# A change to a kernel

A Trainium2 kernel in Tile for eight cores. Each change is traced through the code before it is run; then its result is given, and at the end why.

## The inputs

From the reference program:

~~~python
kernel_name = 'mk_seq_preln_d1_jaxref_r4_29c9e0'
_drawn_inputs = setup_float32
def setup_float32(seed: int=0):
    np.random.seed(seed)
    _w = jnp.asarray
    def _L0_attn_setup():
        import jax, jax.numpy as jnp
        import numpy as np
        NUM_HEADS = 16
        def _l2_normalize_complex(z):
            n = jnp.sqrt(jnp.sum(jnp.abs(z) ** 2, axis=-1, keepdims=True))
            return z / n
        key = jax.random.key(0)
        k1, k2, k3, k4 = jax.random.split(key, 4)
        B, S, D = (4, 1024, 512)
        scale = 1.0 / np.sqrt(D)
        return {'x': jax.random.normal(k1, (B, S, D), dtype=jnp.float32), 'W_q': jax.random.normal(k2, (D, D), dtype=jnp.float32) * scale, 'W_kv': jax.random.normal(k3, (D, D), dtype=jnp.float32) * scale, 'W_o': jax.random.normal(k4, (D, D), dtype=jnp.float32) * scale}
    _L0_attn_in = _L0_attn_setup()
    def _L0_ffn_setup():
        import jax, jax.numpy as jnp
        import numpy as np
        B, S, H, I = (1, 64, 512, 1536)
        def _quantized_matmul(x, w, scale):
            wq = w.astype(jnp.float8_e4m3fn).astype(x.dtype)
            y = jnp.einsum('bsi,io->bso', x, wq)
            return y * scale
        key = jax.random.key(0)
        ks = jax.random.split(key, 7)
        return {'x': jax.random.normal(ks[0], (B, S, H), dtype=jnp.float32), 'gate_w': jax.random.normal(ks[1], (H, I), dtype=jnp.float32) * 0.02, 'up_w': jax.random.normal(ks[2], (H, I), dtype=jnp.float32) * 0.02, 'down_w': jax.random.normal(ks[3], (I, H), dtype=jnp.float32) * 0.02, 'gate_scale': jax.random.uniform(ks[4], (I,), dtype=jnp.float32, minval=0.5, maxval=1.5), 'up_scale': jax.random.uniform(ks[5], (I,), dtype=jnp.float32, minval=0.5, maxval=1.5), 'down_scale': jax.random.uniform(ks[6], (H,), dtype=jnp.float32, minval=0.5, maxval=1.5)}
    _L0_ffn_in = _L0_ffn_setup()
    _d = {'L0_attn_x': _L0_attn_in['x'], 'L0_attn_W_q': _L0_attn_in['W_q'], 'L0_attn_W_kv': _L0_attn_in['W_kv'], 'L0_attn_W_o': _L0_attn_in['W_o'], 'L0_ffn_gate_w': _L0_ffn_in['gate_w'], 'L0_ffn_up_w': _L0_ffn_in['up_w'], 'L0_ffn_down_w': _L0_ffn_in['down_w'], 'L0_ffn_gate_scale': _L0_ffn_in['gate_scale'], 'L0_ffn_up_scale': _L0_ffn_in['up_scale'], 'L0_ffn_down_scale': _L0_ffn_in['down_scale']}
    _x0 = _d['L0_attn_x']
    _d['L0_attn_x'] = jax.random.normal(jax.random.fold_in(jax.random.key(0), 1), (4, 512, 512), dtype=_x0.dtype)
    del _x0
    return _d
def setup_float32(seed=0):
    import zlib
    import numpy as np
    out = dict(_drawn_inputs(seed))
    spreads = {}
    factors = {}
    for name, (base, spread) in spreads.items():
        noise = np.random.default_rng([zlib.crc32(name.encode()), seed]).standard_normal(out[name].shape)
        drawn = base * np.exp(spread * noise) if base else spread * noise
        out[name] = jnp.asarray(drawn.astype(out[name].dtype))
    for name, factor in factors.items():
        out[name] = (out[name] * factor).astype(out[name].dtype)
    return out
def setup_inputs():
    return {k: jnp.asarray(v).astype(jnp.bfloat16) for k, v in setup_float32(0).items()}
~~~

## The kernel

This version passes the check below.

~~~python
import numpy as np
from concourse import mybir
from concourse.libnrt import (
    PhysicalAddress,
    get_dma_mask_from_physical,
    logical_to_physical_core_id,
)
BF = mybir.dt.bfloat16
F32 = mybir.dt.float32
U16 = mybir.dt.uint16
I32 = mybir.dt.int32
ACTF = mybir.ActivationFunctionType
ALU = mybir.AluOpType
AB = ("core_a", "core_b")
ALL = ("core_a", "core_b", "hbm")
E20 = float(np.exp(20.0))
def input_shard_spec():
    return {
        "L0_attn_x": (AB, "hbm", None),
        "L0_attn_W_q": ("hbm", AB),
        "L0_attn_W_o": (ALL, None),
        "L0_ffn_gate_w": ("hbm", AB),
        "L0_ffn_up_w": ("hbm", AB),
        "L0_ffn_down_w": (AB, "hbm"),
        "L0_ffn_down_scale": ("hbm",),
        "L0_ffn_up_scale": (AB,),
    }
def _bf16(a):
    import ml_dtypes
    return np.ascontiguousarray(a.astype(ml_dtypes.bfloat16))
def _constants():
    n = np.arange(32)
    re = np.zeros((32, 16))
    im = np.zeros((32, 16))
    g_rr = np.zeros((16, 32))
    g_ii = np.zeros((16, 32))
    g_x = np.zeros((16, 32))
    alt = (-1.0) ** n
    re[:, 0] = 1 / np.sqrt(32)
    im[:, 0] = alt / np.sqrt(32)
    g_rr[0] = 1 / 32
    g_ii[0] = alt / 32
    for j in range(1, 16):
        c = np.cos(2 * np.pi * j * n / 32)
        s = np.sin(2 * np.pi * j * n / 32)
        re[:, j] = np.sqrt(2 / 32) * c
        im[:, j] = -np.sqrt(2 / 32) * s
        g_rr[j] = c / 32
        g_ii[j] = -c / 32
        g_x[j] = -s / 32
    fwd = np.zeros((128, 128))
    for h in range(4):
        for r, m in enumerate((re, im)):
            fwd[h * 32 : h * 32 + 32, r * 64 + h * 16 : r * 64 + h * 16 + 16] = m
    inv = np.zeros((128, 3, 128))
    for h in range(4):
        for half in range(2):
            r = slice(half * 64 + h * 16, half * 64 + h * 16 + 16)
            for t, g in enumerate((g_rr, g_ii, g_x)):
                inv[r, t, h * 32 : h * 32 + 32] = g
    ones = np.kron(np.eye(8), np.ones((16, 16)))
    return _bf16(np.concatenate([np.eye(128), fwd, ones, inv.reshape(128, 384), np.triu(np.ones((128, 128))), np.ones((128, 128))], axis=1))
def _phys(arm, rank):
    lg = arm.logical - arm.logical % 8 + rank
    return logical_to_physical_core_id(lg, arm.node_id_4 & 1, trn_type="TRN2")
def _mask(arm, src, dst):
    return get_dma_mask_from_physical(_phys(arm, src), _phys(arm, dst))
def _send(cc, arm, dst, out_ap, in_ap, sem):
    pa = PhysicalAddress.from_phys(_phys(arm, dst), node_id=arm.node_id_4)
    cc.remote_dma(
        out_ap,
        in_ap,
        remote_sem=sem,
        pid=pa.pnc,
        routing_id=pa.rid,
        dma_engine_mask=_mask(arm, arm.logical % 8, dst),
    )
def kernel(tc, ins, outs):
    nc = tc.nc
    x_d, wq_d, wkv_d, wo_d = (ins["L0_attn_" + k] for k in ("x", "W_q", "W_kv", "W_o"))
    gw_d, uw_d, dw_d = (ins["L0_ffn_" + k] for k in ("gate_w", "up_w", "down_w"))
    gs_d, us_d, ds_d = (ins["L0_ffn_" + k] for k in ("gate_scale", "up_scale", "down_scale"))
    out = outs[0]
    const_d = nc.inline_tensor(_constants(), name="const_tab")
    ET = mybir.EngineType
    with (
        tc.sbuf_pool(name="w", bufs=1) as wp,
        tc.sbuf_pool(name="work", bufs=2) as sp,
        tc.psum_pool(name="pt", bufs=2) as pt,
        tc.psum_pool(name="pa", bufs=4) as pa,
        tc.psum_pool(name="po", bufs=1) as po,
        tc.manual_schedule(engines={ET.PE, ET.Activation, ET.DVE, ET.SP, ET.Pool}),
    ):
        qall, oall = (wp.tile([128, 8, 256], BF, name=n) for n in ("qall", "oall"))
        gall = [wp.tile([128, 8, 256], BF, name=f"gall{j}") for j in range(3)]
        uall = [wp.tile([128, 8, 256], BF, name=f"uall{j}") for j in range(3)]
        dall = wp.tile([128, 8, 768], BF, name="dall")
        carry = wp.tile([128, 4], F32, name="carry")
        yall = [wp.tile([128, 8, w], BF, name=f"yall{i}") for i, w in enumerate((512, 256, 256))]
        x_sb = wp.tile([128, 2, 512], BF, name="x_sb")
        const = wp.tile([128, 1024], BF, name="const")
        raw = {k: wp.tile([128, 768], BF, name="raw_" + k) for k in "gud"}
        wraw = {"q": wp.tile([128, 2, 128], BF, name="w_q"), "o": wp.tile([64, 512], BF, name="w_o")}
        wkv_sb = wp.tile([128, 4, 512], BF, name="wkv_sb")
        dsc = wp.tile([128, 256], BF, name="dsc")
        scl = wp.tile([12, 128], BF, name="scl")
        ush = wp.tile([128, 3], F32, name="ush")
        ush_raw = wp.tile([128, 3], BF, name="ush_raw")
        ident, fwd, ones = const[:, 0:128], const[:, 128:256], const[:, 256:384]
        upper, rest = const[:, 768:896], const[:, 768:1024]
        inv = const[:, 384:768].rearrange("p (t n) -> p t n", t=3)
        nc.sync.dma_start(out=x_sb[:, 0, :], in_=x_d[0, 0:128, :])
        nc.scalar.dma_start(out=const[:, 0:256], in_=const_d[:, 0:256])
        nc.sync.dma_start(out=x_sb[:, 1, :], in_=x_d[0, 128:256, :])
        nc.gpsimd.dma_start(out=wraw["q"][:], in_=wq_d[:, :].rearrange("(c p) d -> p c d", p=128))
        for q, h in ((nc.scalar, 0), (nc.sync, 1)):
            w = slice(h * 256, h * 256 + 256)
            q.dma_start(out=wkv_sb[:, :, w], in_=wkv_d[:, w].rearrange("(c p) d -> p c d", p=128))
        nc.gpsimd.dma_start(out=wraw["o"][:], in_=wo_d[:, :])
        nc.sync.dma_start(out=const[:, 256:1024], in_=const_d[:, 256:1024])
        nc.sync.dma_start(out=raw["g"][:].rearrange("p (k i) -> p k i", k=2), in_=gw_d[:, :].rearrange("(k p) i -> p k i", p=128))
        nc.sync.dma_start(out=raw["u"][:].rearrange("p (k i) -> p k i", k=2), in_=uw_d[:, :].rearrange("(k p) i -> p k i", p=128))
        nc.scalar.preload_act_table_set("natural_log_exp_and_others")
        warm = wp.tile([128, 512], BF, name="warm")
        zero = wp.tile([128, 4], F32, name="zero")
        eps = wp.tile([128, 1], F32, name="eps")
        nc.vector.memset(warm[:], 0.0)
        nc.vector.memset(zero[:], 0.0)
        nc.vector.memset(eps[:], 1e-5)
        scaled_eps = wp.tile([128, 1], F32, name="scaled_eps")
        ten = wp.tile([128, 1], F32, name="ten")
        nc.vector.memset(scaled_eps[:], 1e-5 * E20)
        nc.vector.memset(ten[:], 10.0)
        mhalf = wp.tile([128, 1], F32, name="mhalf")
        nc.vector.memset(mhalf[:], -0.5)
        def warmup(n, pool=po, tag="o1"):
            ps = pool.tile([128, 512], F32, tag=tag, name="warm_ps")
            for k in range(n):
                nc.tensor.matmul(ps[:], lhsT=warm[:, 0:128], rhs=warm[:], start=k == 0, stop=k == n - 1)
        warmup(6)
        cc_cm = tc.collective(
            replica_groups=[list(range(8))],
            shared_outs=[qall[:], oall[:], dall[:], carry[:], *(t[:] for t in (*gall, *uall, *yall))],
            sems=11,
        )
        with cc_cm as cc:
            def gather(dst, src, i):
                inc = cc.remote_dma_broadcast_einops(
                    dst, src, remote_sem=cc.sems[i], repeat="R p f -> S p R f"
                )
                cc.wait_inc(cc.sems[i], inc, acquire=[dst])
            st = wp.tile([128, 2, 6], F32, name="st1")
            mv = wp.tile([128, 2, 2], F32, name="mv1")
            rs = wp.tile([128, 2], F32, name="rs1")
            xn = wp.tile([128, 2, 512], BF, name="xn1")
            xnT = wp.tile([128, 4, 256], BF, name="xnT")
            def stats(i):
                nc.vector.bn_stats(out=st[:, i, :], in_=x_sb[:, i, :])
                nc.vector.bn_aggr(out=mv[:, i, :], in_=st[:, i, :])
                nc.scalar.activation(out=rs[:, i : i + 1], in_=mv[:, i, 1:2], func=ACTF.Ln, bias=eps[:])
                nc.scalar.activation(out=rs[:, i : i + 1], in_=rs[:, i : i + 1], func=ACTF.Exp, scale=-0.5)
            def apply(i):
                nc.vector.tensor_scalar(
                    out=xn[:, i, :], in0=x_sb[:, i, :], scalar1=mv[:, i, 0:1], scalar2=rs[:, i : i + 1],
                    op0=ALU.subtract, op1=ALU.mult,
                )
            def turn(i):
                ps = pt.tile([128, 4, 128], BF, tag="tp", name="tp")
                for k in range(4):
                    nc.tensor.transpose(ps[:, k, :], xn[:, i, k * 128 : (k + 1) * 128], ident)
                return ps
            wsh = {k: wp.tile([128, 256], BF, name="wsh_" + k) for k in wraw}
            def prep(k, tag, evac):
                if k == "o":
                    ps = po.tile([128, 4, 64], BF, tag=tag, name="ps_wo")
                    for m in range(4):
                        nc.tensor.transpose(ps[:, m, :], wraw[k][:, m * 128 : (m + 1) * 128], ident[0:64, 0:64])
                else:
                    ps = po.tile([128, 2, 2, 64], F32, tag=tag, name="ps_w")
                    for c in range(2):
                        nc.tensor.matmul(
                            ps[:, :, c, :],
                            lhsT=wraw[k][:, c, :],
                            rhs=fwd.rearrange("p (r f) -> p r f", r=2),
                            start=True,
                            stop=True,
                        )
                evac(out=wsh[k][:], in_=ps[:].rearrange("p a b -> p (a b)" if k == "o" else "p r c f -> p (r c f)"))
            wkvT = wp.tile([128, 4, 512], BF, name="wkvT")
            def prep_kv(m, evac):
                ps = pa.tile([128, 2, 2, 2, 64], F32, tag="acc", name="ps_w")
                for c in range(4):
                    nc.tensor.matmul(
                        ps[:, c // 2, :, c % 2, :],
                        lhsT=wkv_sb[:, c, m * 128 : (m + 1) * 128],
                        rhs=fwd.rearrange("p (r f) -> p r f", r=2),
                        start=True,
                        stop=True,
                    )
                evac(out=wkvT[:, m, :], in_=ps[:].rearrange("p a b c d -> p (a b c d)"))
            stats(0)
            expo = wp.tile([128, 128], BF, name="expo")
            nc.vector.tensor_scalar(out=expo[:], in0=ident, scalar1=99.5, scalar2=-100.0, op0=ALU.mult, op1=ALU.add)
            prep("q", "o0", nc.scalar.copy)
            gather(qall[:], wsh["q"][:], 1)
            nc.gpsimd.dma_start(out=raw["d"][:].rearrange("p (j n) -> p j n", j=3), in_=dw_d[:, :].rearrange("(j p) n -> p j n", p=128))
            nc.gpsimd.dma_start(out=dsc[:], in_=ds_d[:].unsqueeze(0).to_broadcast([128, 256]))
            nc.gpsimd.dma_start(out=scl[:], in_=gs_d[:].rearrange("(c p) -> c p", p=128))
            nc.gpsimd.dma_start(out=ush_raw[:], in_=us_d[:].rearrange("(j p) -> p j", p=128))
            warmup(1)
            nc.vector.bn_stats(out=st[:, 1, :], in_=x_sb[:, 1, :])
            nc.vector.bn_aggr(out=mv[:, 1, :], in_=st[:, 1, :])
            apply(0)
            nc.scalar.activation(out=rs[:, 1:2], in_=mv[:, 1, 1:2], func=ACTF.Ln, bias=eps[:])
            nc.scalar.activation(out=rs[:, 1:2], in_=rs[:, 1:2], func=ACTF.Exp, scale=-0.5)
            prep_kv(0, nc.scalar.copy)
            t0 = turn(0)
            apply(1)
            nc.vector.tensor_copy(out=xnT[:, :, 0:128], in_=t0[:])
            prep_kv(1, nc.scalar.copy)
            t1 = turn(1)
            nc.vector.tensor_copy(out=xnT[:, :, 128:256], in_=t1[:])
            prep_kv(2, nc.scalar.copy)
            prep_kv(3, nc.vector.tensor_copy)
            prep("o", "o0", nc.scalar.copy)
            gather(oall[:], wsh["o"][:], 2)
            qt = {k: [wp.tile([128, 768], BF, name=n + k) for n in ("ex_", "mg_", "t_", "q_")] for k in "gud"}
            dus = wp.tile([128, 768], BF, name="dus")
            def down_scales(j):
                if j == 0:
                    nc.vector.tensor_copy(out=ush[:], in_=ush_raw[:])
                nc.vector.tensor_scalar(
                    out=dus[:, j * 256 : (j + 1) * 256], in0=dsc[:], scalar1=ush[:, j : j + 1], scalar2=None, op0=ALU.mult
                )
            def quantize(k, step):
                ex, mg, t, q = qt[k]
                eng = nc.vector if k == "g" else nc.gpsimd
                if step == 0:
                    nc.vector.tensor_scalar(
                        out=ex[:].bitcast(U16), in0=raw[k][:].bitcast(U16), scalar1=0x7F80, scalar2=None, op0=ALU.bitwise_and
                    )
                elif step == 1:
                    nc.vector.tensor_scalar(
                        out=mg[:], in0=ex[:], scalar1=2.0**-6, scalar2=24.0, op0=ALU.max, op1=ALU.mult
                    )
                elif step == 2:
                    eng.tensor_tensor(out=t[:], in0=raw[k][:], in1=mg[:], op=ALU.add)
                elif step == 3:
                    o, a, b = q[:], t[:], mg[:]
                    if k != "d":
                        o = o.rearrange("p (j k i) -> p j k i", j=3, k=2)
                        a, b = (v.rearrange("p (k j i) -> p j k i", j=3, k=2) for v in (a, b))
                    eng.tensor_tensor(out=o, in0=a, in1=b, op=ALU.subtract)
                else:
                    eng.tensor_tensor(out=q[:], in0=q[:], in1=dus[:], op=ALU.mult)
            def gather_gu(j):
                inc = 0
                for dst, k in ((gall, "g"), (uall, "u")):
                    inc += cc.remote_dma_broadcast_einops(
                        dst[j][:], qt[k][3][:, j * 256 : (j + 1) * 256], remote_sem=cc.sems[4 + j], repeat="R p f -> S p R f"
                    )
                cc.wait_inc(cc.sems[4 + j], inc, acquire=[gall[j][:], uall[j][:]])
            def project(kind, g, r, st, banks):
                ps = banks[2 * g + r][:]
                st[r] = ps
                for k in range(4):
                    f0 = g * 256 + r * 128
                    lhsT = wkvT[:, k, f0 : f0 + 128] if kind == "kv" else qall[:, 2 * k + g, r * 128 : (r + 1) * 128]
                    nc.tensor.matmul(ps, lhsT=lhsT, rhs=xnT[:, k, :], start=k == 0, stop=k == 3)
            def square(st, r):
                st["sq", r] = sp.tile([128, 256], BF, tag=f"sq{r}", name="sq")
                nc.scalar.activation(out=st["sq", r][:], in_=st[r], func=ACTF.Square)
            def norm_sum(st):
                st["pn"] = pn = pt.tile([128, 256], F32, tag="tp", name="pn")
                for r in range(2):
                    nc.tensor.matmul(pn[:], lhsT=ones, rhs=st["sq", r][:], start=r == 0, stop=r == 1)
            def norm_ln(st):
                st["ln"] = sp.tile([128, 256], F32, tag="ln", name="ln")
                nc.scalar.activation(out=st["ln"][:], in_=st["pn"][:], func=ACTF.Ln)
            def norm_exp(st):
                st["rn"] = sp.tile([128, 256], F32, tag="rn", name="rn")
                nc.scalar.activation(out=st["rn"][:], in_=st["ln"][:], func=ACTF.Exp, scale=-0.5)
            ka, kb, qa, qb = {}, {}, {}, {}
            tot = wp.tile([128, 4], F32, name="tot")
            kn = [wp.tile([128, 2, 256], BF, name=f"kn{g}") for g in range(2)]
            csum = [wp.tile([128, 2, 256], BF, name=f"cs{g}") for g in range(2)]
            cs = {(g, i): csum[g][:, :, i * 128 : (i + 1) * 128] for g in range(2) for i in range(2)}
            qn = [wp.tile([128, 2, 256], BF, name=f"qn{g}") for g in range(2)]
            def keys(g, kv):
                for r in range(2):
                    nc.vector.scalar_tensor_tensor(
                        out=kn[g][:, r, :], in0=kv[r], scalar=1.0, in1=kv["rn"][:],
                        op0=ALU.mult, op1=ALU.mult, accum_out=tot[:, 2 * g + r : 2 * g + r + 1],
                    )
            qraw = wp.tile([128, 2, 128], BF, name="qraw")
            def queries(g, qp, i):
                tk = slice(i * 128, (i + 1) * 128)
                for r in range(2):
                    nc.vector.tensor_tensor(out=qn[g][:, r, tk], in0=qp[r][:, tk], in1=qp["rn"][:, tk], op=ALU.mult)
            def copy_queries(g, qp, r):
                nc.scalar.copy(out=qraw[:, r, :], in_=qp[r][:, 128:256])
            def finish_queries(g, qp):
                nc.gpsimd.tensor_tensor(
                    out=qn[g][:, :, 128:256], in0=qraw[:],
                    in1=qp["rn"][:, 128:256].unsqueeze(1).to_broadcast([128, 2, 128]), op=ALU.mult,
                )
            def scan(g):
                for r in range(2):
                    n = kn[g][:, r, 0:128]
                    nc.vector.tensor_tensor_scan(
                        out=cs[g, 0][:, r, :], data0=n, data1=n, initial=0.0, op0=ALU.add, op1=ALU.bypass
                    )
            quantize("u", 0)
            quantize("g", 0)
            quantize("u", 1)
            quantize("g", 1)
            def bank(pool, tag):
                return pool.tile([128, 256], F32, tag=tag, name="ps_p")
            kbanks = [bank(pa, "acc") for _ in range(4)]
            project("kv", 0, 0, ka, kbanks)
            square(ka, 0)
            project("kv", 0, 1, ka, kbanks)
            square(ka, 1)
            project("kv", 1, 0, kb, kbanks)
            square(kb, 0)
            project("kv", 1, 1, kb, kbanks)
            square(kb, 1)
            norm_sum(ka)
            norm_ln(ka)
            qbanks = [bank(po, "o0"), bank(po, "o1")]
            norm_sum(kb)
            norm_exp(ka)
            norm_ln(kb)
            project("q", 0, 0, qa, qbanks)
            square(qa, 0)
            norm_exp(kb)
            project("q", 0, 1, qa, qbanks)
            square(qa, 1)
            quantize("u", 2)
            quantize("u", 3)
            quantize("g", 2)
            quantize("g", 3)
            quantize("d", 0)
            knT = [wp.tile([128, 2, 128], BF, name="knT0"), wp.tile([128, 2, 2, 128], BF, name="knT1")]
            base = wp.tile([128, 2], F32, name="base")
            def turn_keys():
                ps = pt.tile([128, 3, 128], BF, tag="tp", name="ps_kt")
                for r in range(2):
                    nc.tensor.transpose(ps[:, r, :], kn[0][:, r, 128:256], ident)
                nc.tensor.transpose(ps[:, 2, 0:12], scl[:], ident[0:12, 0:12])
                return ps
            def turn_both():
                ps = pt.tile([128, 2, 2, 128], BF, tag="tp", name="ps_kt")
                for r in range(2):
                    for i in range(2):
                        nc.tensor.transpose(ps[:, r, i, :], kn[1][:, r, i * 128 : (i + 1) * 128], ident)
                return ps
            def busy(n):
                for k in range(n):
                    nc.tensor.matmul(kbanks[2][:], lhsT=warm[:, 0:128], rhs=warm[:, 0:256], start=k == 0, stop=k == n - 1)
            keys(0, ka)
            keys(1, kb)
            qbanks += [bank(pa, "acc"), bank(pa, "acc")]
            project("q", 1, 0, qb, qbanks)
            square(qb, 0)
            norm_sum(qa)
            norm_ln(qa)
            norm_exp(qa)
            project("q", 1, 1, qb, qbanks)
            square(qb, 1)
            kt1 = turn_both()
            nc.scalar.copy(out=knT[1][:], in_=kt1[:])
            busy(2)
            norm_sum(qb)
            norm_ln(qb)
            busy(2)
            sums1 = pt.tile([128, 2, 256], F32, tag="tp", name="sums1")
            for r in range(2):
                nc.tensor.matmul(sums1[:, r, :], lhsT=knT[1][:, r, 0, :], rhs=rest, start=True, stop=False)
                nc.tensor.matmul(sums1[:, r, 128:256], lhsT=knT[1][:, r, 1, :], rhs=upper, start=False, stop=True)
            kt0 = turn_keys()
            def all_sums(r):
                nc.scalar.activation(out=csum[1][:, r, :], in_=sums1[:, r, :], func=ACTF.Identity, bias=carry[:, 2 + r : 3 + r])
            def later_sums(r):
                nc.vector.tensor_scalar(
                    out=cs[0, 1][:, r, :], in0=sums[:, r, :], scalar1=base[:, r : r + 1], scalar2=None, op0=ALU.add
                )
            for arm in tc.SwitchCoreId([ET.Pool]):
                r = arm.logical % 8
                if r % 2 == 0:
                    _send(cc, arm, r + 1, carry[:], tot[:], cc.sems[3])
                    _send(cc, arm, r, carry[:], zero[:], cc.sems[3])
                m = _mask(arm, r - r % 2, r)
                cc.wait_inc(cc.sems[3], bin(m).count("1"), acquire=[carry[:]])
            gather_gu(0)
            gather_gu(1)
            scan(0)
            quantize("d", 1)
            queries(0, qa, 0)
            queries(0, qa, 1)
            for r in range(2):
                c = cs[0, 0][:, r, :]
                nc.vector.tensor_scalar(out=c, in0=c, scalar1=carry[:, r : r + 1], scalar2=None, op0=ALU.add)
            norm_exp(qb)
            all_sums(0)
            all_sums(1)
            quantize("d", 2)
            nc.gpsimd.tensor_copy(out=base[:], in_=cs[0, 0][:, :, 127])
            scT = wp.tile([128, 12], F32, name="scT")
            vT = [wp.tile([128, 2, 2, 128], BF, name=f"vT{i}") for i in range(2)]
            x1 = [wp.tile([128, 512], F32, name=f"x1_{i}") for i in range(2)]
            xn2T = [wp.tile([128, 4, 128], BF, name=f"xn2T{i}") for i in range(2)]
            wos, prods, vps = [[], []], {}, {}
            def products(i, g, engs):
                tk = slice(i * 128, (i + 1) * 128)
                pr = sp.tile([128, 2, 2, 128], BF, tag=f"pr{g}", name="pr")
                for a in range(2):
                    engs[a].tensor_tensor(
                        out=pr[:, a, :, :], in0=cs[g, i], in1=qn[g][:, a, tk].unsqueeze(1).to_broadcast([128, 2, 128]),
                        op=ALU.mult,
                    )
                prods[i, g] = pr
            def inverse(i, g):
                pr = prods[i, g]
                vps[i, g] = [pa.tile([128, 128], F32, tag="acc", name="ps_v") for _ in range(2)]
                for n, (a, b, t) in enumerate(((0, 0, 0), (0, 1, 2), (1, 0, 2), (1, 1, 1))):
                    for h in range(2):
                        rows = slice(h * 64, h * 64 + 64)
                        nc.tensor.matmul(
                            vps[i, g][h][:], lhsT=inv[rows, t, :], rhs=pr[rows, a, b, :], start=n == 0, stop=n == 3
                        )
            def evacuate_values(i, g, engs):
                for h in range(2):
                    engs[h](out=vT[i][:, h, g, :], in_=vps[i, g][h][:])
            def start_out(i, pool, tags, residual):
                wos[i] = [pool.tile([128, 256], F32, tag=tag, name="ps_o") for tag in tags]
                if residual:
                    for half, ps in enumerate(wos[i]):
                        w = slice(half * 256, half * 256 + 256)
                        nc.tensor.matmul(ps[:], lhsT=ident, rhs=x_sb[:, i, w], start=True, stop=False)
            def project_out(i, g, first, last):
                for half, ps in enumerate(wos[i]):
                    for h in range(2):
                        nc.tensor.matmul(
                            ps[:].rearrange("p (r f) -> p r f", r=4),
                            lhsT=vT[i][:, h, g, :],
                            rhs=oall[:].rearrange("p r (m f) -> p r m f", m=4)[:, 4 * half : 4 * half + 4, 2 * g + h, :],
                            start=first and h == 0,
                            stop=last and h == 1,
                        )
            def tiny(name, dt=F32):
                return sp.tile([128, 1], dt, tag=name, name=name)
            def rows2(i, h):
                return x1[i][:, h * 256 : h * 256 + 256] if i else wos[i][h][:]
            def stats2(i):
                st, mv = sp.tile([128, 2, 6], F32, tag="st", name="st"), sp.tile([128, 2], F32, tag="mv", name="mv")
                y, nb = tiny("y"), tiny("nb")
                for h in range(2):
                    nc.vector.bn_stats(out=st[:, h, :], in_=rows2(i, h))
                nc.vector.bn_aggr(out=mv[:], in_=st[:])
                if i == 0:
                    nc.scalar.activation(out=y[:], in_=mv[:, 1:2], func=ACTF.Ln, bias=scaled_eps[:], scale=E20)
                else:
                    nc.gpsimd.tensor_tensor(out=y[:], in0=mv[:, 1:2], in1=eps[:], op=ALU.add)
                    nc.gpsimd.tensor_tensor(out=y[:], in0=y[:], in1=mhalf[:], op=ALU.pow)
                return mv, y, nb
            def shift2(mv, y, nb):
                nc.vector.scalar_tensor_tensor(
                    out=nb[:], in0=mv[:, 0:1], scalar=-1.0, in1=y[:], op0=ALU.mult, op1=ALU.mult
                )
            def apply2(i, mv, y, nb):
                xn = sp.tile([128, 512], BF, tag="xn2", name="xn2")
                nc.vector.tensor_scalar(
                    out=xn[:, 0:256], in0=rows2(i, 0), scalar1=mv[:, 0:1], scalar2=y[:], op0=ALU.subtract, op1=ALU.mult
                )
                nc.scalar.activation(out=xn[:, 256:512], in_=rows2(i, 1), func=ACTF.Identity, bias=nb[:], scale=y[:])
                return xn
            def center(mv, y):
                xc = sp.tile([128, 512], BF, tag="xn2", name="xc")
                nmean = tiny("nb")
                nc.vector.tensor_scalar(out=nmean[:], in0=mv[:, 0:1], scalar1=-1.0, scalar2=None, op0=ALU.mult)
                for c0, c1 in ((0, 256), (256, 384)):
                    h = c0 // 256
                    nc.vector.tensor_scalar(
                        out=xc[:, c0:c1], in0=wos[0][h][:, c0 - 256 * h : c1 - 256 * h], scalar1=mv[:, 0:1], scalar2=None,
                        op0=ALU.subtract,
                    )
                diag0 = diagonal(y)
                nc.scalar.activation(out=xc[:, 384:512], in_=wos[0][1][:, 128:256], func=ACTF.Identity, bias=nmean[:])
                return xc, diag0
            def diagonal(y):
                d = sp.tile([128, 128], BF, tag="diag", name="diag")
                nc.scalar.activation(out=d[:], in_=expo[:], func=ACTF.Exp, scale=y[:], bias=ten[:])
                return d
            def scale_transpose(xc, d, engs, between):
                banks = []
                for h in range(2):
                    ps = pt.tile([128, 2, 128], F32, tag="tp", name="tp2")
                    banks.append(ps)
                    for k in range(2):
                        f0 = (2 * h + k) * 128
                        nc.tensor.matmul(ps[:, k, :], lhsT=xc[:, f0 : f0 + 128], rhs=d[:], start=True, stop=True)
                between()
                for h in range(2):
                    engs[h](out=xn2T[0][:, 2 * h : 2 * h + 2, :], in_=banks[h][:])
            def keep_residual(i):
                for h in range(2):
                    w = slice(h * 256, h * 256 + 256)
                    if i:
                        nc.vector.tensor_tensor(out=x1[i][:, w], in0=wos[i][h][:], in1=x_sb[:, i, w], op=ALU.add)
                    else:
                        nc.vector.tensor_copy(out=x1[i][:, w], in_=wos[i][h][:])
            def transpose2(i, xn, engs):
                for h in range(2):
                    ps = pt.tile([128, 2, 128], BF, tag="tp", name="tp2")
                    for k in range(2):
                        f0 = (2 * h + k) * 128
                        nc.tensor.transpose(ps[:, k, :], xn[:, f0 : f0 + 128], ident)
                    engs[h](out=xn2T[i][:, 2 * h : 2 * h + 2, :], in_=ps[:])
            fT = [wp.tile([128, 12, 128], BF, name=f"fT{i}") for i in range(2)]
            order = [(ab, j) for j in range(3) for ab in range(4)]
            def gate_up(i, pair, pool=pa, tags=("acc", "acc"), between=None):
                banks = []
                for wall, tag in zip((gall, uall), tags):
                    ps = pool.tile([128, 4, 128], F32, tag=tag, name="ps_f")
                    banks.append(ps)
                    for q in range(2):
                        ab, j = order[2 * pair + q]
                        for k in range(4):
                            h, kk = divmod(k, 2)
                            nc.tensor.matmul(
                                ps[:, q, :],
                                lhsT=wall[j][:, 2 * ab + h, kk * 128 : (kk + 1) * 128],
                                rhs=xn2T[i][:, k, :],
                                start=k == 0,
                                stop=k == 3,
                            )
                    if between:
                        between()
                        between = None
                return banks
            def activate(i, pair, banks):
                sg = sp.tile([128, 2, 128], BF, tag="sg", name="sg", bufs=3)
                for q in range(2):
                    ab, j = order[2 * pair + q]
                    c = 3 * ab + j
                    nc.scalar.activation(out=sg[:, q, :], in_=banks[0][:, q, :], func=ACTF.Silu, scale=scT[:, c : c + 1])
                nc.vector.tensor_tensor(
                    out=fT[i][:, 2 * pair : 2 * pair + 2, :], in0=banks[1][:, 0:2, :], in1=sg[:], op=ALU.mult
                )
            def ffn_in(i, pair):
                activate(i, pair, gate_up(i, pair))
            def down_step(i, ps, part, n):
                ab, j = order[n]
                if part is None:
                    o, rhs = ps[:].rearrange("p (h n) -> p h n", h=2), dall[:, 2 * ab : 2 * ab + 2, j * 256 : (j + 1) * 256]
                else:
                    c0 = j * 256 + part % 2 * 128
                    o, rhs = ps[:, 0:128], dall[:, 2 * ab + part // 2, c0 : c0 + 128]
                nc.tensor.matmul(o, lhsT=fT[i][:, n, :], rhs=rhs, start=n == 0, stop=n == 11)
            def down_bank(tag):
                return (pt if tag == "tp" else po).tile([128, 512], F32, tag=tag, name="ps_d")
            def down(i, tag, part=None):
                ps = down_bank(tag)
                for n in range(12):
                    down_step(i, ps, part, n)
                return ps
            def down_pair(i, tags):
                a, b = (down_bank(t) for t in tags)
                for n in range(10):
                    down_step(i, a, 0, n)
                for n in range(4):
                    down_step(i, b, 1, n)
                for n in range(10, 12):
                    down_step(i, a, 0, n)
                for n in range(4, 12):
                    down_step(i, b, 1, n)
                return a, b
            def residual(ps, i, n, c0, width):
                a = c0 - outs_at[n]
                nc.vector.tensor_tensor(
                    out=yall[n][:, 0, a : a + width], in0=ps[:, :width], in1=x1[i][:, c0 : c0 + width], op=ALU.add
                )
            outs_at = (0, 0, 256)
            def finish(pieces):
                for arm in tc.SwitchCoreId([ET.Pool, ET.SP]):
                    r = arm.logical % 8
                    for i, n, width, step in pieces:
                        w = slice(outs_at[n], outs_at[n] + width)
                        sem = cc.sems[8 + n]
                        if r:
                            for a in range(0, width, step):
                                _send(cc, arm, 0, yall[n][:, r, a : a + step], yall[n][:, 0, a : a + step], sem)
                        else:
                            inc = width // step * sum(bin(_mask(arm, k, 0)).count("1") for k in range(1, 8))
                            cc.wait_inc(sem, inc, acquire=[yall[n][:]])
                            nc.sync.dma_start(
                                out=out[:, :, :].rearrange("b (h i p) f -> p (b h) i f", h=2, i=2)[:, :, i, w],
                                in_=yall[n][:],
                            )
            both = (nc.scalar.copy, nc.vector.tensor_copy)
            act, dve = (nc.scalar.copy,) * 2, (nc.vector.tensor_copy,) * 2
            products(0, 0, (nc.vector, nc.vector))
            start_out(0, po, ("o0", "o1"), True)
            queries(1, qb, 0)
            inverse(0, 0)
            nc.scalar.copy(out=knT[0][:], in_=kt0[:, 0:2, :])
            for r in range(2):
                copy_queries(1, qb, r)
            evacuate_values(0, 0, act)
            finish_queries(1, qb)
            products(0, 1, (nc.vector, nc.vector))
            nc.vector.tensor_copy(out=scT[:], in_=kt0[:, 2, 0:12])
            sums = pt.tile([128, 2, 128], F32, tag="tp", name="sums")
            for r in range(2):
                nc.tensor.matmul(sums[:, r, :], lhsT=knT[0][:, r, :], rhs=upper, start=True, stop=True)
            inverse(0, 1)
            evacuate_values(0, 1, act)
            later_sums(0)
            later_sums(1)
            products(1, 1, (nc.vector, nc.vector))
            products(1, 0, (nc.gpsimd, nc.vector))
            project_out(0, 0, False, False)
            project_out(0, 1, False, True)
            inverse(1, 1)
            inverse(1, 0)
            evacuate_values(1, 1, act)
            ln0 = stats2(0)
            gather_gu(2)
            quantize("d", 3)
            start_out(1, pa, ("acc", "acc"), False)
            project_out(1, 1, True, False)
            xc0, diag0 = center(*ln0[:2])
            evacuate_values(1, 0, act)
            scale_transpose(xc0, diag0, (nc.vector.tensor_copy, nc.scalar.copy), lambda: down_scales(0))
            down_scales(1)
            down_scales(2)
            quantize("d", 4)
            gather(dall[:], qt["d"][3][:], 7)
            project_out(1, 0, False, True)
            nc.scalar.preload_act_table_set("silu_and_others")
            p0 = gate_up(0, 0, pt, ("tp", "tp"))
            p1 = gate_up(0, 1)
            keep_residual(1)
            ln1 = stats2(1)
            activate(0, 0, p0)
            keep_residual(0)
            activate(0, 1, p1)
            shift2(*ln1)
            xn1 = apply2(1, *ln1)
            p2 = gate_up(0, 2)
            activate(0, 2, p2)
            p3 = gate_up(0, 3, po, ("o0", "o1"))
            activate(0, 3, p3)
            p4 = gate_up(0, 4, between=lambda: transpose2(1, xn1, both))
            activate(0, 4, p4)
            ffn_in(0, 5)
            ffn_in(1, 0)
            d0 = down(0, "tp")
            ffn_in(1, 1)
            residual(d0, 0, 0, 0, 512)
            finish([(0, 0, 512, 512)])
            for p in range(2, 6):
                ffn_in(1, p)
            for part, ps in enumerate(down_pair(1, ("o0", "o1"))):
                residual(ps, 1, 1, part * 128, 128)
            for part in (2, 3):
                residual(down(1, "tp", part), 1, 2, part * 128, 128)
            finish([(1, 1, 256, 128), (1, 2, 256, 128)])
~~~

## The check

Each version is built for the chip and then run in the instruction-level simulator with its race detector on. The run must end, and the outputs must be finite and agree with the reference within bounds. A version can fail by a data race, a semaphore race, a deadlock, NaN or inf, wrong values, a read of memory that it has not written, or a refusal by the build. The simulator fills memory that was never written with NaN and refuses most reads of bytes that still belong to an earlier tile. Tile gives a tile its slot at its first write; tiles of one tag take their slots in the order in which the code first writes them, while other ready work may be reordered; a deadlock over slots is found when the kernel is built.

## Change 1, to the kernel above

~~~diff
--- before.py
+++ after.py
@@ -13,7 +13,6 @@
 ALU = mybir.AluOpType
 AB = ("core_a", "core_b")
 ALL = ("core_a", "core_b", "hbm")
-E20 = float(np.exp(20.0))
 def input_shard_spec():
     return {
         "L0_attn_x": (AB, "hbm", None),
@@ -127,10 +126,6 @@
         nc.vector.memset(warm[:], 0.0)
         nc.vector.memset(zero[:], 0.0)
         nc.vector.memset(eps[:], 1e-5)
-        scaled_eps = wp.tile([128, 1], F32, name="scaled_eps")
-        ten = wp.tile([128, 1], F32, name="ten")
-        nc.vector.memset(scaled_eps[:], 1e-5 * E20)
-        nc.vector.memset(ten[:], 10.0)
         mhalf = wp.tile([128, 1], F32, name="mhalf")
         nc.vector.memset(mhalf[:], -0.5)
         def warmup(n, pool=po, tag="o1"):
@@ -199,8 +194,6 @@
                     )
                 evac(out=wkvT[:, m, :], in_=ps[:].rearrange("p a b c d -> p (a b c d)"))
             stats(0)
-            expo = wp.tile([128, 128], BF, name="expo")
-            nc.vector.tensor_scalar(out=expo[:], in0=ident, scalar1=99.5, scalar2=-100.0, op0=ALU.mult, op1=ALU.add)
             prep("q", "o0", nc.scalar.copy)
             gather(qall[:], wsh["q"][:], 1)
             nc.gpsimd.dma_start(out=raw["d"][:].rearrange("p (j n) -> p j n", j=3), in_=dw_d[:, :].rearrange("(j p) n -> p j n", p=128))
@@ -438,8 +431,9 @@
                     for half, ps in enumerate(wos[i]):
                         w = slice(half * 256, half * 256 + 256)
                         nc.tensor.matmul(ps[:], lhsT=ident, rhs=x_sb[:, i, w], start=True, stop=False)
-            def project_out(i, g, first, last):
-                for half, ps in enumerate(wos[i]):
+            def project_out(i, g, first, last, halves=(0, 1)):
+                for half in halves:
+                    ps = wos[i][half]
                     for h in range(2):
                         nc.tensor.matmul(
                             ps[:].rearrange("p (r f) -> p r f", r=4),
@@ -459,7 +453,7 @@
                     nc.vector.bn_stats(out=st[:, h, :], in_=rows2(i, h))
                 nc.vector.bn_aggr(out=mv[:], in_=st[:])
                 if i == 0:
-                    nc.scalar.activation(out=y[:], in_=mv[:, 1:2], func=ACTF.Ln, bias=scaled_eps[:], scale=E20)
+                    nc.scalar.activation(out=y[:], in_=mv[:, 1:2], func=ACTF.Ln, bias=eps[:])
                 else:
                     nc.gpsimd.tensor_tensor(out=y[:], in0=mv[:, 1:2], in1=eps[:], op=ALU.add)
                     nc.gpsimd.tensor_tensor(out=y[:], in0=y[:], in1=mhalf[:], op=ALU.pow)
@@ -475,23 +469,18 @@
                 )
                 nc.scalar.activation(out=xn[:, 256:512], in_=rows2(i, 1), func=ACTF.Identity, bias=nb[:], scale=y[:])
                 return xn
-            def center(mv, y):
+            def center(mv, y, between_act, between_dve):
                 xc = sp.tile([128, 512], BF, tag="xn2", name="xc")
+                d = sp.tile([128, 128], BF, tag="diag", name="diag")
                 nmean = tiny("nb")
+                between_dve()
                 nc.vector.tensor_scalar(out=nmean[:], in0=mv[:, 0:1], scalar1=-1.0, scalar2=None, op0=ALU.mult)
-                for c0, c1 in ((0, 256), (256, 384)):
-                    h = c0 // 256
-                    nc.vector.tensor_scalar(
-                        out=xc[:, c0:c1], in0=wos[0][h][:, c0 - 256 * h : c1 - 256 * h], scalar1=mv[:, 0:1], scalar2=None,
-                        op0=ALU.subtract,
-                    )
-                diag0 = diagonal(y)
-                nc.scalar.activation(out=xc[:, 384:512], in_=wos[0][1][:, 128:256], func=ACTF.Identity, bias=nmean[:])
-                return xc, diag0
-            def diagonal(y):
-                d = sp.tile([128, 128], BF, tag="diag", name="diag")
-                nc.scalar.activation(out=d[:], in_=expo[:], func=ACTF.Exp, scale=y[:], bias=ten[:])
-                return d
+                nc.vector.tensor_scalar(out=xc[:, 0:256], in0=wos[0][0][:], scalar1=mv[:, 0:1], scalar2=None, op0=ALU.subtract)
+                between_act()
+                nc.scalar.activation(out=y[:], in_=y[:], func=ACTF.Exp, scale=-0.5)
+                nc.vector.tensor_scalar(out=d[:], in0=ident, scalar1=y[:], scalar2=None, op0=ALU.mult)
+                nc.scalar.activation(out=xc[:, 256:512], in_=wos[0][1][:], func=ACTF.Identity, bias=nmean[:])
+                return xc, d
             def scale_transpose(xc, d, engs, between):
                 banks = []
                 for h in range(2):
@@ -519,25 +508,24 @@
                     engs[h](out=xn2T[i][:, 2 * h : 2 * h + 2, :], in_=ps[:])
             fT = [wp.tile([128, 12, 128], BF, name=f"fT{i}") for i in range(2)]
             order = [(ab, j) for j in range(3) for ab in range(4)]
-            def gate_up(i, pair, pool=pa, tags=("acc", "acc"), between=None):
-                banks = []
-                for wall, tag in zip((gall, uall), tags):
-                    ps = pool.tile([128, 4, 128], F32, tag=tag, name="ps_f")
-                    banks.append(ps)
-                    for q in range(2):
-                        ab, j = order[2 * pair + q]
-                        for k in range(4):
-                            h, kk = divmod(k, 2)
-                            nc.tensor.matmul(
-                                ps[:, q, :],
-                                lhsT=wall[j][:, 2 * ab + h, kk * 128 : (kk + 1) * 128],
-                                rhs=xn2T[i][:, k, :],
-                                start=k == 0,
-                                stop=k == 3,
-                            )
-                    if between:
+            def gate_up(i, pair, pool=pa, tags=("acc", "acc"), between=None, halves=1):
+                banks = [pool.tile([128, 4, 128], F32, tag=tag, name="ps_f") for tag in tags]
+                n = 4 // halves
+                steps = [(q, b, k) for q in range(2) for c in range(halves) for b in range(2) for k in range(c * n, c * n + n)]
+                if halves == 1:
+                    steps.sort(key=lambda t: (t[1], t[0], t[2]))
+                for at, (q, b, k) in enumerate(steps):
+                    if between and at == 8:
                         between()
-                        between = None
+                    ab, j = order[2 * pair + q]
+                    h, kk = divmod(k, 2)
+                    nc.tensor.matmul(
+                        banks[b][:, q, :],
+                        lhsT=(gall, uall)[b][j][:, 2 * ab + h, kk * 128 : (kk + 1) * 128],
+                        rhs=xn2T[i][:, k, :],
+                        start=k == 0,
+                        stop=k == 3,
+                    )
                 return banks
             def activate(i, pair, banks):
                 sg = sp.tile([128, 2, 128], BF, tag="sg", name="sg", bufs=3)
@@ -630,16 +618,20 @@
             quantize("d", 3)
             start_out(1, pa, ("acc", "acc"), False)
             project_out(1, 1, True, False)
-            xc0, diag0 = center(*ln0[:2])
-            evacuate_values(1, 0, act)
-            scale_transpose(xc0, diag0, (nc.vector.tensor_copy, nc.scalar.copy), lambda: down_scales(0))
+            xc0, diag0 = center(
+                *ln0[:2],
+                lambda: nc.scalar.copy(out=vT[1][:, 0, 0, :], in_=vps[1, 0][0][:]),
+                lambda: nc.vector.tensor_copy(out=vT[1][:, 1, 0, :], in_=vps[1, 0][1][:]),
+            )
+            project_out(1, 0, False, True, halves=(0,))
+            scale_transpose(xc0, diag0, (nc.scalar.copy, nc.vector.tensor_copy), lambda: down_scales(0))
             down_scales(1)
             down_scales(2)
             quantize("d", 4)
             gather(dall[:], qt["d"][3][:], 7)
-            project_out(1, 0, False, True)
+            project_out(1, 0, False, True, halves=(1,))
             nc.scalar.preload_act_table_set("silu_and_others")
-            p0 = gate_up(0, 0, pt, ("tp", "tp"))
+            p0 = gate_up(0, 0, pt, ("tp", "tp"), halves=2)
             p1 = gate_up(0, 1)
             keep_residual(1)
             ln1 = stats2(1)
~~~

### Trace

1. Hunks in order.
- The constant `E20` goes. So do `scaled_eps`, `ten` and their two DVE memsets, and `expo` with its DVE `tensor_scalar`.
- `project_out` gains `halves=(0, 1)` and indexes `wos[i][half]`.
- `stats2(0)` uses `bias=eps[:]` with no scale.
- `center` takes two callbacks. It makes `d` itself (tag `diag`) and splits xc at column 256: DVE on `wos[0][0]`, ACT on `wos[0][1]`. `diagonal` goes.
- `gate_up` builds both banks first and walks a `steps` list, with a new `halves`.
- At the call site, `evacuate_values(1, 0, act)` becomes one ACT and one DVE copy. `project_out(1, 0, ...)` is split around `scale_transpose`, whose two evacuation engines are swapped. `p0` uses `halves=2`.

2. Is a removed name still read? `scaled_eps` and `E20` were read in `stats2(0)`, now `bias=eps[:]`. `ten` and `expo` were read only in `diagonal`, whose one caller was `center`. `eps` is memset to 1e-5 near the start and is already read by `stats`. `mhalf` stays for `stats2(1)`. No reader is orphaned.

3. Is the new arithmetic the same function? Before: y = ln(e^20(var + 1e-5)) = ln(var + 1e-5) + 20. The diagonal of `expo` was 99.5 - 100 = -0.5, so diag = exp(-0.5 ln(var + 1e-5) - 10 + 10); off the diagonal the exponent was hugely negative, giving about 0. Now y = ln(var + 1e-5), then `func=ACTF.Exp, scale=-0.5` gives (var + 1e-5)^-0.5, and `d = ident * y` gives that on the diagonal and exact zero elsewhere. Both d are bf16. The values match to rounding.

4. Does the second ACT write of `y` reach the DVE reader? The order in code is Ln into y, Exp y into y, then `nc.vector.tensor_scalar(out=d[:], in0=ident, scalar1=y[:], ...)`. Tile tracks the write after write and the cross-engine read, so d waits for Exp. The operands are SBUF, with an fp32 [128,1] pointer scalar beside a bf16 stream; the Trainium skill's VectorE page lets a pointer scalar have its own dtype. All start at partition 0.

5. Is the activation table right? Ln and Exp come before `preload_act_table_set("silu_and_others")` in ACT's code order, and the set loaded earlier is `natural_log_exp_and_others`, which holds both. Nothing needing exp was moved past the silu load.

6. Do the two callbacks fill the same bytes as `evacuate_values(1, 0, act)`? That function wrote `vT[1][:, h, 0, :]` from `vps[1, 0][h]` for h = 0, 1. The ACT lambda writes `vT[1][:, 0, 0, :]` from `vps[1, 0][0]`; the DVE lambda writes `vT[1][:, 1, 0, :]` from `vps[1, 0][1]`. The set is complete, and both run inside `center`, before `project_out(1, 0, False, True, halves=(0,))` reads them. The two vps tiles are separate `acc` tiles, hence separate banks, so ACT and DVE reading together do not meet.

7. Could the engine orders form a cycle? With scheduling manual, each queue is taken in code order.
- PE: inverse(1,1), inverse(1,0), project_out(1,1), project_out(1,0) half 0, four transposing matmuls, project_out(1,0) half 1, p0.
- ACT: evacuate(1,1), Ln, copy vps[1,0][0], Exp, Identity, copy of bank 0, silu load.
- DVE: stats of row block 0, copy vps[1,0][1], nmean, xc 0:256, d, down_scales(0), copy of bank 1, down_scales(1) and (2).

DVE's copy needs PE inverse(1,0), which precedes every PE instruction that waits on this DVE group. ACT's copy needs the same. Half 0 on PE needs those two copies. DVE's d needs ACT's Exp, which needs only Ln and ACT's earlier copy. ACT's Identity needs nmean, which stands before d on DVE. The transposing matmuls need xc and d, and nothing earlier on ACT or DVE waits for them. Every edge points forward.

8. Slots of `acc` (4): inverse(0,0) takes 2, inverse(0,1) 2, inverse(1,1) 2, inverse(1,0) 2, wos[1] 2, p1 2. inverse(1,0) needs vps[0,1] freed, by the earlier `evacuate_values(0, 1, act)`. wos[1] needs vps[1,1] freed, by `evacuate_values(1, 1, act)`, before Ln on ACT. p1 needs vps[1,0] freed by the two callbacks, which do not depend on p1. It then leaves wos[1] live until `keep_residual(1)`. p2 waits for that, and for nothing behind itself.

9. Does splitting `project_out(1, 0)` break an accumulation? wos[1][0] gets start at project_out(1,1), h=0, then three more matmuls, with stop on its half-0 call. wos[1][1] does the same, later. Each half is its own bank, and the PSUM page clears bits by bank and quadrant, so the matmuls into `tp` banks between them clear nothing of wos[1][1]. `keep_residual(1)` and `stats2(1)` come after both calls.

10. `gate_up(0, 0, ..., halves=2)`: n = 2. Trips: (q0,b0,k0), (0,0,1), (0,1,0), (0,1,1), (0,0,2), (0,0,3), (0,1,2), (0,1,3), then q1 likewise; 16 in all, last (1,1,3). Does any start clear an open group? In bank 0, q0 stops at its k3 (trip 6) and q1 starts at trip 9. Bank 1: stop at trip 8, start at trip 11. Each bank has one open group at a time; groups interleave only across banks.

11. With `halves=1`, n = 4, and sorting by (b, q, k) gives the old order: gate q0 k0..3, q1, then up. `at == 8` calls `between` after eight gate matmuls, the old place, so `transpose2(1, xn1, both)` for p4 still sits between the two walls. Creating both tiles early does not take slots; first writes still come in bank order 0, 1.

12. `tp` (2 slots): scale_transpose's two banks, then p0's two. p0 bank 0 waits for ACT's copy of bank 0, bank 1 for DVE's copy of bank 1. DVE reaches it after down_scales(0), whose inputs are early DMAs. k0, k1 read xn2T slices 0:2 (ACT), k2, k3 read 2:4 (DVE); all are written before. Neither copy waits on p0.

13. Tags and coverage: `nb` is still first written by nmean, then by ln1's nb, within 2 slots. `xn2` goes to xc then xn1. xc columns 0:256 and 256:512 cover all 512, so no column is unwritten. DVE reads `o0` and ACT reads `o1`, distinct banks; p3 takes them after `keep_residual(0)`. SBUF use only shrinks.

14. Weighing: no fault was met. The riskiest new access is PE's half-0 read of `vT[1][:, 1, 0, :]`, now written by DVE; `between_dve()` at the head of `center` closes it, with the tracked dependency. The forecast is that this version will pass.

Verdict before the run: it passes the check (chance of passing: 94 in 100).

### Result

The version passed the check.

## Why change 1 passed

A near version read memory that it had not written, or went out of bounds:

~~~text
concourse.bass_interp.WorkerFailure: Worker process crashed during simulation: 2 (exit code 1), 4 (exit code 1), 6 (exit code 1)
Worker 2 raised RuntimeError: Attempt to read data for sbuf tensor vT1_1425 (id: 85) accessed memory that's uninitialized
(The other workers' errors are in this exception's `raised`, and on stderr.)
~~~

From that version to this one:

~~~diff
--- before.py
+++ after.py
@@ -619,5 +619,4 @@
             start_out(1, pa, ("acc", "acc"), False)
             project_out(1, 1, True, False)
-            project_out(1, 0, False, True, halves=(0,))
             xc0, diag0 = center(
                 *ln0[:2],
@@ -625,4 +624,5 @@
                 lambda: nc.vector.tensor_copy(out=vT[1][:, 1, 0, :], in_=vps[1, 0][1][:]),
             )
+            project_out(1, 0, False, True, halves=(0,))
             scale_transpose(xc0, diag0, (nc.scalar.copy, nc.vector.tensor_copy), lambda: down_scales(0))
             down_scales(1)
~~~

The easiest place to break was the read of `vT[1]` by `project_out(1, 0, False, True, halves=(0,))`. Its g = 0 half, `vT[1][:, h, 0, :]`, used to be filled by `evacuate_values(1, 0, act)`. Now two callbacks inside `center` fill it: ACT writes h = 0 from `vps[1, 0][0]` and DVE writes h = 1 from `vps[1, 0][1]`. Those copies enter the program only when `center(...)` is called, so the half-0 projection must stand after that call, as it does here.

The near version differs only in having the projection one statement earlier, before `center`. A read written before its producer has no earlier write to depend on, and the next writes merely follow it. The message, "sbuf tensor vT1_1425 ... uninitialized", names the tensor but not the reader. By the code the reader is this projection, the one line that moved: g = 1 had been written by `evacuate_values(1, 1, act)`, while nothing had written g = 0.

The deciding rule is that tracked dependencies follow the order in which the code issues accesses. It comes from the code and from the message. The reshuffled `gate_up` also holds: each bank has one group open at a time (bank 0 stops at trip 6 and starts again at 9; bank 1 at 8 and 11), matching the zero-region rule on the Trainium skill's PSUM page.

On a chip. No chip run of this version is shown, and a pass in the simulator leaves that open.

The trace in hindsight. Step 6 decided it: it matched both callbacks to the bytes that `evacuate_values(1, 0, act)` had written and placed them "before `project_out(1, 0, False, True, halves=(0,))` reads them". Step 14 chose the right access but credited `between_dve()`; the near version has that callback too, and what differs is the projection's place after `center`. Step 9's count, one start plus three matmuls per half, and step 10's 16 trips recount correctly. The pass settles, for the simulator, the queue order of step 7 and the slots of steps 8 and 12.

To carry over. When a producer moves into callbacks that a helper runs, check that every reader is issued after the helper's call and that the callbacks together write every slice the old call wrote.
